# A change to a kernel

A Trainium2 kernel in raw Bass. Each change is traced through the code before it is run; then its result is given, and at the end why.

## The inputs

From the reference program:

~~~python
kernel_name = 'mk_gps_d1_gnn_r32_1caf4e'
~~~

The reference program's inputs, by name, type and shape:

~~~text
x: float32 [3125, 256]
src: int32 [50000]
dst: int32 [50000]
edge_attr_128: float32 [50000, 128]
L0_gnn_W_edge: float32 [128, 256]
L0_gnn_b_edge: float32 [256]
L0_gnn_W1: float32 [256, 256]
L0_gnn_b1: float32 [256]
L0_gnn_W2: float32 [256, 256]
L0_gnn_b2: float32 [256]
L0_gnn_eps: float32 []
L0_gnn_gamma: float32 [256]
L0_gnn_beta: float32 [256]
L0_mix_Wq: float32 [256, 256]
L0_mix_Wkv: float32 [512, 256]
L0_mix_Wproj: float32 [256, 256]
L0_mix_bproj: float32 [256]
L0_ffn_Wr: float32 [256, 8]
L0_ffn_br: float32 [8]
L0_ffn_ln_g: float32 [8, 256]
L0_ffn_ln_b: float32 [8, 256]
L0_ffn_W1: float32 [8, 256, 1024]
L0_ffn_b1: float32 [8, 1024]
L0_ffn_W2: float32 [8, 1024, 256]
L0_ffn_b2: float32 [8, 256]
~~~

## The kernel

This version passes the check below. Parts that the changes do not touch are left out, as marked.

~~~python
import concourse.bass as bass
from concourse import mybir
from contextlib import ExitStack
F32 = mybir.dt.float32
F32R = mybir.dt.float32r
I32 = mybir.dt.int32
ALU = mybir.AluOpType
ACT = mybir.ActivationFunctionType
AX = mybir.AxisListType
PE = mybir.EngineType.PE
DVE = mybir.EngineType.DVE
ACT_ENGINE = mybir.EngineType.Activation
POOL = mybir.EngineType.Pool
P = 128
NODES, DIM = 3125, 256
# ... lines 16 to 18 left out
HALVES = DIM // P
# ... lines 20 to 23 left out
GT = 6
GROUP = GT * P
GROUPS = -(-EDGES // GROUP)
TAIL = EDGES - (GROUPS - 1) * GROUP
PAIRS = GT // 2
# ... lines 29 to 59 left out
    def __init__(self, eng, sem, base=0):
        self.eng, self.sem, self.base, self.n = eng, sem, base, 0
# ... lines 62 to 65 left out
def build(nc, a, out):
    with ExitStack() as ctx:
        def sb(name, shape, dt=F32):
            return ctx.enter_context(nc.sbuf_tensor(name, shape, dt))
        def sem(name):
            return ctx.enter_context(nc.semaphore(name))
# ... lines 72 to 83 left out
        wts = sb("wts", [P, 10752])
        def view(t, lo, *dims):
            n = 1
            for d in dims:
                n *= d
            v = t[:, lo:lo + n]
            if len(dims) == 2:
                v = v.rearrange("p (a b) -> p a b", b=dims[1])
            if len(dims) == 3:
                v = v.rearrange("p (a b c) -> p a b c", b=dims[1], c=dims[2])
            return v
        ea = view(work, 0, 2, GT, EDGE_DIM)
        xg_work = view(work, 1536, 2, GT, DIM)
        xg = [xg_work[:, 0], xg_work[:, 1]]
        msg = view(work, 4608, 2, GT, DIM)
        onehot = view(work, 7680, 2, GT, P)
        table_stage = view(work, 1536, STAGES * CHUNK_TILES, DIM).rearrange("p (u t) d -> p u t d", u=STAGES)
        w_natural = view(work, 7168, 8, DIM)
        z1 = view(work, 0, 2, HALVES, COLS)
        y_cur = [view(work, o, HALVES, CHUNK_TILES * TILE) for o in (0, 1250, 5120, 6370, 7620)]
        ob = view(work, 6400, 2, 2 * CHUNK_TILES, P)
        oa = view(work, 0, 2, 2 * CHUNK_TILES, P)
        rt = view(work, 0, 6, TILES, EXPERTS)
        oh = work[:, 5120:5120 + 4 * CHUNK_TILES * LIST].rearrange("p (u s t c) -> p u s t c", u=2, s=2, t=CHUNK_TILES)
        tok = view(work, 0, TOKS, DIM)
        xeT = view(work, 1024, 2, HALVES, P)
        hid = view(work, 1536, 2, HIDDEN)
        ys = view(work, 3584, YS, DIM)
        raw = [wts[:, u * W_PIECE:(u + 1) * W_PIECE] for u in range(RAWS)]
        raw_hi = [nc.alloc_sbuf_tensor_at(f"raw_hi{u}", [P, W_PIECE], F32R, offset=wts_offset + 4 * (RAWS + u) * W_PIECE)
                  for u in range(RAWS)]
        raw_lo = [nc.alloc_sbuf_tensor_at(f"raw_lo{u}", [P, W_PIECE], F32R, offset=wts_offset + 4 * (2 * RAWS + u) * W_PIECE)
                  for u in range(RAWS)]
        bias = view(wts, 5376, 2, HIDDEN + DIM)
        wsplit = nc.alloc_sbuf_tensor_at("wsplit", [P, 2, 2 * W_COLS], F32R, offset=hT_offset)
        xeT_hi = nc.alloc_sbuf_tensor_at("xeT_hi", [P, 2, HALVES, P], F32R, offset=work_offset + 4 * 5120)
        xeT_lo = nc.alloc_sbuf_tensor_at("xeT_lo", [P, 2, HALVES, P], F32R, offset=work_offset + 4 * 5632)
        hidT_hi = nc.alloc_sbuf_tensor_at("hidT_hi", [P, HIDDEN // P, P], F32R, offset=work_offset + 4 * 6144)
        hidT_lo = nc.alloc_sbuf_tensor_at("hidT_lo", [P, HIDDEN // P, P], F32R, offset=work_offset + 4 * 7168)
        h_hi = nc.alloc_sbuf_tensor_at("h_hi", [P, 2, HALVES, COLS], F32R, offset=work_offset + 4 * 1792)
# ... lines 124 to 130 stand in the diff
        rel = early[0:GROUPS, 1536:1536 + GROUP]
        src_i = early[0:GROUPS, 2304:2304 + GROUP].bitcast(I32)
        src_f = early[0:GROUPS, 3072:3072 + GROUP]
        span = early[0:GROUPS, 3840:3840 + GROUP]
        qn = view(early, 2304, HALVES, COLS)
        dinv = view(early, 3200, 2, HALVES, COLS)
        relT = sb("relT", [P, GROUPS, GT])
        srcT = sb("srcT", [P, GROUPS, GT], I32)
        idx_cur = sb("idx_cur", [P, GT], I32)
        base_row = sb("base_row", [1, P], I32)
        miss_i = sb("miss_i", [1, 1], I32)
        gstat = sb("gstat", [GROUPS, 4])
        w_edge = sb("w_edge", [P, DIM])
        eaT = sb("eaT", [P, 2, GT, P])
        w1 = sb("w1", [P, HALVES, DIM])
        w2_offset = next_offset()
        w2 = sb("w2", [P, HALVES, DIM])
        w1_hi = sb("w1_hi", [P, HALVES, DIM], F32R)
        w1_lo = sb("w1_lo", [P, HALVES, DIM], F32R)
        w2_hi = sb("w2_hi", [P, HALVES, DIM], F32R)
        w2_lo = nc.alloc_sbuf_tensor_at("w2_lo", [P, HALVES, DIM], F32R, offset=w2_offset)
        wqT = sb("wqT", [P, HALVES, DIM])
        wkvT = sb("wkvT", [P, HALVES, 2 * DIM])
        wpT = sb("wpT", [P, HALVES, DIM])
        wr = sb("wr", [P, HALVES, EXPERTS])
        turn_route = sb("turn_route", [P, HALVES * (P + EXPERTS)])
        wc = turn_route[:, P:P + HALVES * EXPERTS].rearrange("p (h e) -> p h e", h=HALVES)
        wc_rows = sb("wc_rows", [P, HALVES, 2 * XROWS - EXPERTS])
        xw = sb("xw", [XROWS, SPLIT * TILE])
        br = sb("br", [P, EXPERTS])
        b_edge = sb("b_edge", [P, DIM])
        cvec = sb("cvec", [P, 5, HALVES])
# ... lines 163 to 171 left out
        ident = sb("ident", [P, P])
# ... lines 173 to 206 left out
        banks = ctx.enter_context(nc.psum_tensor("banks", [P, 8 * 512], F32))
        bank = [banks[:, i * 512:(i + 1) * 512] for i in range(8)]
# ... lines 209 to 220 left out
        xw_T = sem("xw_T")
        xw_scaled = sem("xw_scaled")
        top_ready = sem("top_ready")
        top_T = sem("top_T")
        miss_known = sem("miss_known")
        small_in = sem("small_in")
        ids_in = sem("ids_in")
        pool_chain = sem("pool_chain")
        pool_passed = sem("pool_passed")
        consts_made = sem("consts_made")
        dve_chain = sem("dve_chain")
        var_ready = sem("var_ready")
        sd_ready = sem("sd_ready")
        ln_ready = sem("ln_ready")
        xn_ready = sem("xn_ready")
        rows_ready = sem("rows_ready")
        rows_stored = [sem(f"rows_stored{i}") for i in range(STAGES)]
        ids_memset = sem("ids_memset")
        rel_ready = sem("rel_ready")
        ids_T = sem("ids_T")
        tables_ready = sem("tables_ready")
        wT_ready = sem("wT_ready")
        wT_copied = sem("wT_copied")
        ea_in = [sem(f"ea_in{u}") for u in range(2)]
        idx_ready = sem("idx_ready")
        h_zero = sem("h_zero")
        xg_in = [[sem(f"xg_in{u}_{q}") for q in range(PAIRS)] for u in range(NB)]
        eaT_ps = sem("eaT_ps")
        eaT_ready = sem("eaT_ready")
        e_ready = sem("e_ready")
        sums_done = sem("sums_done")
        msg_ready = sem("msg_ready")
# ... lines 253 to 260 stand in the diff
        mx_k = sem("mx_k")
        mx_q = sem("mx_q")
        mx_q_out = sem("mx_q_out")
        mx_qT = sem("mx_qT")
        mx_ctx = sem("mx_ctx")
        ctx_masked = sem("ctx_masked")
        attn_w_ps = sem("attn_w_ps")
        attn_w_copied = sem("attn_w_copied")
        den_ps = sem("den_ps")
        den_out = sem("den_out")
        den_inv = sem("den_inv")
        qn_ready = sem("qn_ready")
        ao_ps = sem("ao_ps")
        ao_ready = sem("ao_ready")
        pass_done = sem("pass_done")
        pass_tables = sem("pass_tables")
        pass_T = sem("pass_T")
        pass_begun = sem("pass_begun")
        edges_done = sem("edges_done")
        x_again = sem("x_again")
        w12_high = sem("w12_high")
        w12_low = sem("w12_low")
        h_high = sem("h_high")
        h_low = sem("h_low")
        z_low = sem("z_low")
        z1_ps = sem("z1_ps")
        z1_ready = sem("z1_ready")
        z2_ps = sem("z2_ps")
        z2_ready = sem("z2_ready")
        bn_sd = sem("bn_sd")
        bn_step = sem("bn_step")
        y_relu = sem("y_relu")
        y_sum = sem("y_sum")
# ... lines 294 to 347 left out
            v = nodes[:, :, c * CHUNK_TILES * TILE:(c + 1) * CHUNK_TILES * TILE]
            return v.rearrange("q h (p k) -> q h k p", k=CHUNK_TILES)
        def node_rows(dram, sbuf, c):
            d = dram[c * CHUNK_TILES * TILE:(c + 1) * CHUNK_TILES * TILE, :].rearrange("(p t) d -> p (t d)", p=TILE)
            sbuf = sbuf.rearrange("p t d -> p (t d)")
            return [(d[0:DMA_ROWS], sbuf[0:DMA_ROWS]), (d[DMA_ROWS:TILE], sbuf[DMA_ROWS:TILE])]
        def load_edges(sp, g, n, u, fresh):
            if not fresh:
                sp.wait_ge(eaT_ps, n - 1)
            rows = a["edge_attr_128"][bass.ds(g * GROUP, GROUP), :].rearrange("(p j) d -> p (j d)", j=GT)
            sp.dma_start(ea[:, u].rearrange("p j d -> p (j d)"), rows).then_inc(ea_in[u], 16)
        def load_tail(sp, n, u):
            sp.wait_ge(eaT_ps, n - 1)
            sp.dma_start(ea[0:TAIL, u, 0], a["edge_attr_128"][(GROUPS - 1) * GROUP:EDGES, :]).then_inc(ea_in[u], 16)
        def transpose_edges(pe, n, r, u, fresh=False, tiles=GT):
            pe.wait_ge(ea_in[u], 16 * (r + 1))
            if not fresh:
                pe.wait_ge(eaT_ready, n)
            for j in range(tiles):
                last = nc.tensor.transpose(bank[j // 3][:, (j % 3) * P:(j % 3 + 1) * P], ea[:, u, j], ident[:])
            return last
        def embed_edges(pe, n, u, fresh=False):
            pe.wait_ge(eaT_ready, n + 1)
            for q in range(PAIRS):
                if not fresh:
                    pe.wait_ge(sums_done, PAIRS * (n - 1) + q + 1)
                b = bank[2 + q]
                for k in range(2):
                    last = nc.tensor.matmul(b[:, k * DIM:(k + 1) * DIM], eaT[:, u, 2 * q + k], w_edge[:],
                                            start=True, stop=True)
                last.then_inc(e_ready, 1)
        def embed_tail(pe, n, u):
            pe.wait_ge(eaT_ready, n + 1)
# ... lines 381 to 411 stand in the diff
                act.wait_ge(e_ready, PAIRS * (n - 1 + alone))
            nc.scalar.copy(eaT[:, u].rearrange("p (b k) c -> p b (k c)", b=2), eaT_out).then_inc(eaT_ready, 1)
        def copy_tail(act, n, u):
            act.wait_ge(eaT_ps, n + 1)
            act.wait_ge(e_ready, PAIRS * (n - 1))
            nc.scalar.copy(eaT[:, u, 0], eaT_out[:, 0, 0:P]).then_inc(eaT_ready, 1)
        def relu_tail(act, n, u):
            act.wait_ge(sums_done, PAIRS * (n + 1))
            nc.scalar.activation(msg[:, u, 0], msg[:, u, 0], ACT.Relu).then_inc(msg_ready, PAIRS)
        def relu_messages(act, n, u):
            for q in range(PAIRS):
                act.wait_ge(sums_done, PAIRS * n + q + 1)
                nc.scalar.activation(msg[:, u, 2 * q:2 * q + 2], msg[:, u, 2 * q:2 * q + 2], ACT.Relu
                                     ).then_inc(msg_ready, 1)
        def mark_window(dve, g, u):
            nc.vector.tensor_tensor(onehot[:, u], iota_f[:].unsqueeze(1).to_broadcast([P, GT, P]),
                                    relT[:, bass.ds(g, 1)].rearrange("p a j -> p (a j)").unsqueeze(2).to_broadcast([P, GT, P]),
                                    ALU.is_equal).then_inc(onehot_ready, 1)
        def mark_from_psum(dve, g, u):
            dve.wait_ge(mx_ctx, g // 2)
            nc.vector.tensor_tensor(onehot[:, u], numbers.unsqueeze(1).to_broadcast([P, GT, P]),
                                    relT[:, g].unsqueeze(2).to_broadcast([P, GT, P]), ALU.is_equal).then_inc(onehot_ready, 1)
        def mark_tail(dve, u):
            nc.vector.tensor_scalar(onehot[:, u, 0], iota_f[:], relT[:, GROUPS - 1, 0:1], None, ALU.is_equal
                                    ).then_inc(onehot_ready, 1)
        def add_tail(dve, n, r, b, u):
            dve.wait_ge(e_ready, PAIRS * (n + 1))
            dve.wait_ge(xg_in[b][0], 32 * r + 16)
            nc.vector.tensor_tensor(msg[:, u, 0], bank[2][:, 0:DIM], xg[b][:, 0], ALU.add).then_inc(sums_done, PAIRS)
        def add_nodes(dve, n, r, b, u):
            for q in range(PAIRS):
                dve.wait_ge(e_ready, PAIRS * n + q + 1)
                dve.wait_ge(xg_in[b][q], 32 * (r + 1))
                nc.vector.tensor_tensor(msg[:, u, 2 * q:2 * q + 2],
# ... lines 446 to 457 stand in the diff
        def rounds_of(b):
            return len(range(b, GROUPS, NB))
        def raw_piece(i):
            e, q = i // W_PIECES, i % W_PIECES
            first = HALVES * HIDDEN // W_PIECE
            if q < first:
                k, c = q * W_PIECE // HIDDEN, q * W_PIECE % HIDDEN
                return a["L0_ffn_W1"][e][k * P:(k + 1) * P, c:c + W_PIECE], raw[i % RAWS]
            rows = W_PIECE // DIM * P
            return (a["L0_ffn_W2"][e][(q - first) * rows:(q - first + 1) * rows, :].rearrange("(c p) d -> p c d", p=P),
                    raw[i % RAWS].rearrange("p (c d) -> p c d", d=DIM))
        def load_raw(sp, i):
            if i >= RAWS:
                sp.wait_ge(raw_low, i - RAWS + 1)
            d, s = raw_piece(i)
            sp.dma_start(s, d).then_inc(raw_in[i % RAWS], 16)
        def store_split(sp, i):
            e, lo = i // W_PIECES, i % W_PIECES * W_PIECE
            sp.wait_ge(raw_low, i + 1)
            sp.dma_start(split_table[e, :, lo:lo + W_PIECE], raw_hi[i % RAWS][:].bitcast(F32)).then_inc(split_stored[i % RAWS], 16)
            sp.dma_start(split_table[e, :, W_COLS + lo:W_COLS + lo + W_PIECE], raw_lo[i % RAWS][:].bitcast(F32)).then_inc(split_stored[i % RAWS], 16)
        def round_high(act, i):
            act.wait_ge(raw_in[i % RAWS], 16 * (i // RAWS + 1))
            if i >= RAWS:
                act.wait_ge(split_stored[i % RAWS], 32 * (i // RAWS))
            nc.scalar.copy(raw_hi[i % RAWS][:], raw[i % RAWS]).then_inc(raw_high, 1)
        def round_low(dve, i):
            dve.wait_ge(raw_high, i + 1)
            if i >= RAWS:
                dve.wait_ge(split_stored[i % RAWS], 32 * (i // RAWS))
            nc.vector.tensor_tensor(raw_lo[i % RAWS][:], raw[i % RAWS], raw_hi[i % RAWS][:].bitcast(F32), ALU.subtract
                                    ).then_inc(raw_low, 1)
# ... lines 490 to 609 left out
        def _(pool):
# ... lines 611 to 615 left out
            step(nc.gpsimd.memset(ident[:], 0.0))
            nc.gpsimd.affine_select(out=ident[:], in_=ident[:], compare_op=ALU.not_equal, fill=1.0, base=0,
# ... lines 618 to 621 left out
            nc.gpsimd.tensor_copy(turn_route[:, 0:P], ident[:]).then_inc(consts_made, 1)
            nc.gpsimd.tensor_copy(turn_route[:, P + HALVES * EXPERTS:], ident[:]).then_inc(consts_made, 1)
# ... lines 624 to 637 left out
            for n in range(GROUPS):
                rows, tiles = (P, GT) if n < GROUPS - 1 else (TAIL, 1)
                if n >= NB:
                    pool.wait_ge(sums_done, PAIRS * (n - NB + 1))
# ... lines 642 to 647 left out
            with pool.If(again > 0):
                with pool.Fori(0, WINDOWS) as w:
                    with pool.Fori(0, GROUPS) as g:
                        m = w * GROUPS + g
                        pool.wait_ge(sums_done, PAIRS * (m + GROUPS))
                        for q in range(PAIRS):
# ... lines 654 to 658 left out
                        for j in range(GT):
# ... lines 660 to 713 left out
        def _(pe):
# ... lines 715 to 718 left out
            def x_transpose(c):
                pe.wait_ge(xn_ready, CHUNK_TILES * (c + 1))
                pe.wait_ge(xT_copied, 3 * c)
                for k in range(CHUNK_TILES):
                    for h in range(HALVES):
                        o = ((k % 2) * HALVES + h) * TILE
                        last = nc.tensor.transpose(bank[k // 2][:, o:o + TILE],
                                                   xs[0:TILE, c * CHUNK_TILES + k, h * P:(h + 1) * P], ident[0:TILE, 0:TILE])
# ... lines 727 to 745 left out
            nc.tensor.transpose(bank[6][0:1, 0:GROUPS], gstat[:, 0:1], ident[0:GROUPS, 0:GROUPS])
            for j in range(GT):
                nc.tensor.transpose(bank[4][:, j * GROUPS:(j + 1) * GROUPS], rel[:, j:GROUP:GT], ident[0:GROUPS, 0:GROUPS])
            nc.tensor.transpose(bank[4][:, GT * GROUPS:(GT + 1) * GROUPS], rel[:, 0:P], ident[0:GROUPS, 0:GROUPS])
            for j in range(GT):
                nc.tensor.transpose(bank[5][:, j * GROUPS:(j + 1) * GROUPS], src_f[:, j:GROUP:GT], ident[0:GROUPS, 0:GROUPS])
            nc.tensor.transpose(bank[5][:, GT * GROUPS:(GT + 1) * GROUPS], src_f[:, 0:P], ident[0:GROUPS, 0:GROUPS]).then_inc(ids_T, 1)
# ... lines 753 to 759 left out
            for rb in range(8):
                for k in range(HALVES):
# ... lines 762 to 767 left out
                    last = nc.tensor.transpose(o, w_natural[:, rb, k * P:(k + 1) * P], ident[:])
# ... lines 769 to 773 left out
            def transpose_group(n):
                transpose_edges(pe, n, n // 2, n % 2, n == 0, GT if n < GROUPS - 1 else 1).then_inc(eaT_ps, 1)
# ... lines 776 to 800 left out
            def context_transpose():
                pe.wait_ge(ctx_masked, 4)
                pe.wait_ge(mx_qT, TILES)
                for h in range(HALVES):
                    last = nc.tensor.transpose(bank[6][:, h * P:(h + 1) * P], ctx_m[:, h], ident[:])
                last.then_inc(attn_w_ps, 1)
            def attn_weights():
                pe.wait_ge(attn_w_copied, 1)
                for h in range(HALVES):
                    last = nc.tensor.matmul(bank[7][:, h * DIM:(h + 1) * DIM], ctxT[:, h], wpT[:, h], start=True, stop=True)
                last.then_inc(attn_w_ps, 1)
            def attn_den(c):
                if c == 0:
                    pe.wait_ge(attn_w_copied, 2)
                    pe.wait_ge(mx_qT, TILES)
                if c >= 1:
                    pe.wait_ge(den_out, 2 * c)
                if c >= 2:
                    pe.wait_ge(ao_ready, 2 * c - 2)
                for h in range(HALVES):
                    last = nc.tensor.matmul(bank[6 + h][:, 0:COLS], ksum_m[:, h], qT[:, h, c * COLS:(c + 1) * COLS],
                                            start=True, stop=True)
                last.then_inc(den_ps, 1)
            def attn_out(c):
                pe.wait_ge(qn_ready, c + 1)
                pe.wait_ge(den_out, 2 * min(c + 2, COL_CHUNKS))
                if c >= 1:
                    pe.wait_ge(ao_ready, 2 * c)
                for o in range(HALVES):
                    for h in range(HALVES):
                        last = nc.tensor.matmul(bank[6 + o][:, 0:COLS], attn_w[:, h, o * P:(o + 1) * P], qn[:, h],
                                                start=(h == 0), stop=(h == 1))
                    last.then_inc(ao_ps, 1)
            pe.wait_ge(xT_copied, 3 * CHUNKS)
            transpose_group(0)
# ... lines 836 to 843 stand in the diff
                    embed_edges(pe, n, n % 2, n == 0)
                else:
                    embed_tail(pe, n, n % 2)
                if n == 0:
                    pe.wait_ge(top_ready, 1)
                    nc.tensor.transpose(bank[6][0:1, 0:GROUPS], gstat[:, 1:2], ident[0:GROUPS, 0:GROUPS]).then_inc(top_T, 1)
                if n == DEN0:
                    attn_weights()
                if n >= 1:
                    aggregate(pe, n - 1, (n - 1) % 2, n == 1)
                if n < 2 * TILES:
                    if n % 2 == 0:
                        mix_kv(n // 2)
                    else:
                        mix_q(n // 2)
                        mix_context(n // 2)
                if n == 2 * TILES:
                    context_transpose()
                if n >= DEN0 and (n - DEN0) % 2 == 0 and (n - DEN0) // 2 < COL_CHUNKS:
# ... lines 863 to 871 stand in the diff
                for j in range(GT):
                    nc.tensor.transpose(bank[4][:, j * GROUPS:(j + 1) * GROUPS], rel[:, j:GROUP:GT], ident[0:GROUPS, 0:GROUPS])
                nc.tensor.transpose(bank[4][:, GT * GROUPS:(GT + 1) * GROUPS], rel[:, 0:P], ident[0:GROUPS, 0:GROUPS]).then_inc(pass_T, 1)
                pe.wait_ge(pass_done, 1)
                with pe.Fori(0, WINDOWS) as w:
                    with pe.Fori(0, GROUPS) as g:
                        n = (w + 1) * GROUPS + g
# ... lines 879 to 885 stand in the diff
            def mlp1_first():
                for o in range(HALVES):
                    for k in range(HALVES):
                        last = nc.tensor.matmul(bank[o][:, 0:COLS], w1[:, k, o * P:(o + 1) * P], hT[:, k, 0:COLS],
                                                start=(k == 0), stop=(k == 1))
                    last.then_inc(z1_ps, 1)
            def mlp1(c, u):
                pe.wait_ge(w12_low, 2)
                pe.wait_ge(h_low, c)
                for o in range(HALVES):
                    pe.wait_ge(z1_ready, 2 * (c - 1) + o + 1)
                    for k in range(HALVES):
                        for m, (w, h) in enumerate(((w1_hi, h_hi), (w1_lo, h_hi), (w1_hi, h_lo))):
                            last = nc.tensor.matmul(bank[o][:, 0:COLS], w[:, k, o * P:(o + 1) * P], h[:, u, k],
                                                    start=(k == 0 and m == 0), stop=(k == 1 and m == 2))
                    last.then_inc(z1_ps, 1)
            def mlp2(c, u):
                pe.wait_ge(w12_low, 2)
                for o in range(HALVES):
                    if c >= 1:
                        pe.wait_ge(z2_ready, 2 * (c - 1) + o + 1)
                    for k in range(HALVES):
                        pe.wait_ge(z_low, 2 * c + k + 1)
                        for m, (w, z) in enumerate(((w2_hi, z_hi), (w2_lo, z_hi), (w2_hi, z_lo))):
                            last = nc.tensor.matmul(bank[2 + o][:, 0:COLS], w[:, k, o * P:(o + 1) * P], z[:, u, k],
                                                    start=(k == 0 and m == 0), stop=(k == 1 and m == 2))
                    last.then_inc(z2_ps, 1)
            mlp1_first()
            for c in range(1, COL_CHUNKS):
                mlp1(c, c % 2)
                mlp2(c - 1, (c - 1) % 2)
                if c == 2:
                    attn_out(COL_CHUNKS - 1)
            mlp2(COL_CHUNKS - 1, (COL_CHUNKS - 1) % 2)
            for k in range(SPLIT):
                last = nc.tensor.transpose(bank[7][0:TILE, k * XROWS:(k + 1) * XROWS], xw[:, k * TILE:(k + 1) * TILE],
                                           ident[0:XROWS, 0:XROWS])
# ... lines 923 to 964 left out
            def slot_transpose(j, u, r, fresh):
# ... lines 966 to 968 left out
                for k in range(HALVES):
                    last = nc.tensor.transpose(bank[0][:, k * P:(k + 1) * P], tok[:, u, k * P:(k + 1) * P], ident[:])
# ... lines 971 to 985 left out
            def slot_hidden_transpose(j, u, fresh):
                for c in range(2):
# ... lines 988 to 990 left out
                    for k in range(4):
                        last = nc.tensor.transpose(bank[3 + c][:, k * P:(k + 1) * P],
                                                   hid[:, u, (4 * c + k) * P:(4 * c + k + 1) * P], ident[:])
# ... lines 994 to 1045 left out
        def _(act):
# ... lines 1047 to 1061 left out
            def copy_xT(c):
                act.wait_ge(xT_ps, c + 1)
                for b, m in enumerate((2, 2, 1)):
                    t = c * CHUNK_TILES + 2 * b
                    nc.scalar.copy(qT[:, :, t * TILE:(t + m) * TILE].rearrange("p h (m c) -> p h m c", m=m),
# ... lines 1067 to 1075 left out
            nc.scalar.copy(wqT[:], bank[3][:].rearrange("p (k c) -> p k c", k=2)).then_inc(wT_copied, 1)
            for k in range(2):
                nc.scalar.copy(wkvT[:, k], bank[4 + k][:]).then_inc(wT_copied, 1)
            nc.scalar.copy(wpT[:], bank[6][:].rearrange("p (k c) -> p k c", k=2)).then_inc(wT_copied, 1)
# ... lines 1080 to 1083 left out
            def mix_kv(t):
# ... lines 1085 to 1090 left out
                nc.scalar.copy(v_t[0:TILE, :, 0:P], bank[6][0:TILE, DIM:2 * DIM].rearrange("p (h c) -> p h c", h=HALVES)
# ... lines 1092 to 1098 left out
            def copy_context():
                act.wait_ge(attn_w_ps, 1)
                nc.scalar.copy(ctxT[:], bank[6][:, 0:HALVES * P].rearrange("p (h c) -> p h c", h=HALVES)
                               ).then_inc(attn_w_copied, 1)
            def copy_attn_w():
                act.wait_ge(attn_w_ps, 2)
                nc.scalar.copy(attn_w[:], bank[7][:].rearrange("p (h c) -> p h c", h=2)).then_inc(attn_w_copied, 1)
            def attn_den(c):
                act.wait_ge(den_ps, c + 1)
                if c >= 2:
                    act.wait_ge(qn_ready, c - 1)
                for h in range(HALVES):
                    nc.scalar.activation(dinv[:, c % 2, h], bank[6 + h][:, 0:COLS],
                                         ACT.Identity, bias=tiny[:]).then_inc(den_out, 1)
            def attn_bias(c):
                for o in range(HALVES):
                    act.wait_ge(ao_ps, 2 * c + o + 1)
                    nc.scalar.activation(qT[:, o, c * COLS:(c + 1) * COLS], bank[6 + o][:, 0:COLS], ACT.Identity,
                                         bias=cvec[:, BPROJ, o:o + 1]).then_inc(ao_ready, 1)
            def copy_group(n):
                if n < GROUPS - 1:
                    copy_edges(act, n, n % 2, n < 2)
                else:
                    copy_tail(act, n, n % 2)
            copy_group(0)
            act.wait_ge(xw_done, CHUNKS)
            nc.scalar.copy(xw[:], bank[7][0:XROWS, 0:SPLIT * TILE]).then_inc(xw_copied, 1)
            for n in range(GROUPS):
                if n + 1 < GROUPS:
                    copy_group(n + 1)
                if 1 <= n <= 2 * TILES:
                    if n % 2 == 1:
                        mix_kv(n // 2)
                    else:
                        mix_q(n // 2 - 1)
                if n == DEN0:
                    copy_attn_w()
                if n > DEN0 and (n - DEN0 - 1) % 2 == 0 and (n - DEN0 - 1) // 2 < COL_CHUNKS:
# ... lines 1137 to 1144 stand in the diff
                    relu_tail(act, n, n % 2)
                if n == 2 * TILES:
                    act.wait_ge(consts_in, CONST_DMAS * 16)
                    copy_context()
                if n >= 2:
                    round_high(act, n - 2)
                if n == 4:
                    act.wait_ge(weights_in, WEIGHT_DMAS * 16)
# ... lines 1153 to 1159 stand in the diff
                    with act.Fori(0, GROUPS) as g:
# ... lines 1161 to 1167 stand in the diff
                if c == 1:
                    act.wait_ge(edges_done, 1)
                if c >= 3:
                    act.wait_ge(z1_ps, 2 * (c - 2) + 2)
                nc.scalar.copy(h_hi[:, u], hT[:, :, c * COLS:(c + 1) * COLS]).then_inc(h_high, 1)
            def mlp1(c, u):
                for o in range(HALVES):
                    act.wait_ge(z1_ps, 2 * c + o + 1)
                    if c >= 2:
                        act.wait_ge(z_low, 2 * (c - 2) + o + 1)
                    nc.scalar.activation(z1[:, u, o], bank[o][:, 0:COLS], ACT.Relu, bias=cvec[:, B1, o:o + 1]
                                         ).then_inc(z1_ready, 1)
            def mlp2(c):
                for o in range(HALVES):
                    act.wait_ge(z2_ps, 2 * c + o + 1)
                    nc.scalar.activation(hT[:, o, c * COLS:(c + 1) * COLS], bank[2 + o][:, 0:COLS], ACT.Identity,
                                         bias=cvec[:, B2, o:o + 1]).then_inc(z2_ready, 1)
            high_h(1, 1)
            mlp1(0, 0)
            for c in range(1, COL_CHUNKS):
                if c + 1 < COL_CHUNKS:
                    high_h(c + 1, (c + 1) % 2)
                mlp1(c, c % 2)
                mlp2(c - 1)
                if c == 2:
                    attn_bias(COL_CHUNKS - 1)
            mlp2(COL_CHUNKS - 1)
            act.wait_ge(bn_step, 1)
            nc.scalar.activation(bns[:, 1], bns[:, 0], ACT.Sqrt).then_inc(bn_sd, 1)
            act.wait_ge(bn_step, 2)
            for c in range(CHUNKS):
                for o in range(HALVES):
# ... lines 1200 to 1235 left out
            def slot_copy(j, fresh):
                for c in range(2):
# ... lines 1238 to 1240 left out
                    nc.scalar.copy(hidT_hi[:, 4 * c:4 * c + 4], bank[3 + c][:].rearrange("p (k c) -> p k c", k=4)
                                   ).then_inc(hidT_high, 1)
            def slot_high(j, u, fresh):
# ... lines 1244 to 1246 left out
                nc.scalar.copy(xeT_hi[:, u], xeT[:, u]).then_inc(xe_hi, 1)
# ... lines 1248 to 1279 left out
        def _(dve):
# ... lines 1281 to 1332 left out
            tail = slice((GT + 1) * GROUPS - 1, (GT + 1) * GROUPS)
            nc.vector.tensor_copy(srcT[:], bank[5][:, 0:GT * GROUPS].rearrange("p (j g) -> p g j", j=GT)
                                  ).then_inc(tables_ready, 1)
            nc.vector.tensor_copy(relT[:], bank[4][:, 0:GT * GROUPS].rearrange("p (j g) -> p g j", j=GT)
# ... lines 1337 to 1356 left out
            def mix_h(t):
                if t >= 2:
                    dve.wait_ge(agg_read, 2 * t - 3)
# ... lines 1360 to 1371 left out
                nc.vector.scalar_tensor_tensor(out=k_t[0:TILE], in0=ek[0:TILE], scalar=1.0, in1=bank[6][0:TILE, 0:DIM],
                                               op0=ALU.min, op1=ALU.add).then_inc(mx_k, 1)
            def mix_q(t):
                dve.wait_ge(mx_q_out, 2 * t + 2)
                nc.vector.scalar_tensor_tensor(out=qT[:, :, t * TILE:(t + 1) * TILE], in0=eq[:], scalar=1.0, in1=by_half(bank[6]),
                                               op0=ALU.min, op1=ALU.add).then_inc(mx_qT, 1)
            def mask_context():
                dve.wait_ge(mx_ctx, TILES)
                for h in range(HALVES):
                    c = bank[7][:, h * (P + 2):h * (P + 2) + P + 1]
                    nc.vector.tensor_tensor(ctx_m[:, h], c[:, 0:P], blocks[:], ALU.mult).then_inc(ctx_masked, 1)
                    nc.vector.tensor_scalar(ksum_m[:, h], blocks[:], c[:, P:P + 1], None, ALU.mult
                                            ).then_inc(ctx_masked, 1)
            def attn_inverse(c, k):
                n = COLS // 2
                d = dinv[:, c % 2, k // 2, k % 2 * n:(k % 2 + 1) * n]
                dve.wait_ge(den_out, 2 * c + 2)
                nc.vector.reciprocal(d, d).then_inc(den_inv, 1)
            def attn_norm(c):
                dve.wait_ge(den_inv, PIECES * (c + 1))
                if c >= 1:
                    dve.wait_ge(ao_ps, 2 * c)
                nc.vector.scalar_tensor_tensor(out=qn, in0=dinv[:, c % 2], scalar=1e6,
                                               in1=qT[:, :, c * COLS:(c + 1) * COLS],
                                               op0=ALU.min, op1=ALU.mult).then_inc(qn_ready, 1)
            def windows_from(g):
                return nc.values_load_multi_w_load_instructions(base_row[0:1, g:g + GT], engines=(DVE,), min_val=0,
                                                                max_val=NODES - 1)[1]
            dve.wait_ge(h_zero, 1)
            h_group(0)
            for n in range(GROUPS):
                if n + 1 < GROUPS:
                    h_group(n + 1)
# ... lines 1405 to 1412 stand in the diff
                    mark_window(dve, n, n % 2)
                else:
                    if n == 2:
                        dve.wait_ge(mx_ctx, 1)
                        step(nc.vector.tensor_copy(numbers, iota_f[:]))
                    mark_from_psum(dve, n, n % 2)
                if n % 2 == 1 and n < 2 * TILES:
                    mix_k(n // 2)
                if n == 2 * TILES:
                    mask_context()
                c, late = (n - DEN0 - 1) // 2, (n - DEN0 - 1) % 2
                if 0 <= c < COL_CHUNKS and not last:
                    attn_inverse(c, 2 * late)
                if last:
                    add_tail(dve, n, n // NB, n % NB, n % 2)
                else:
                    add_nodes(dve, n, n // NB, n % NB, n % 2)
                if n % 2 == 0 and 2 <= n <= 2 * TILES:
                    mix_q(n // 2 - 1)
                if n >= 1 and (n - 1) % GT == 0:
                    starts = windows_from(n - 1)
                if n >= 3:
                    round_low(dve, n - 3)
                if n == 5:
                    dve.wait_ge(w12_high, 1)
                    nc.vector.tensor_tensor(w1_lo[:], w1[:], w1_hi[:].bitcast(F32), ALU.subtract).then_inc(w12_low, 1)
                if n == 7:
                    dve.wait_ge(w12_high, 2)
                    nc.vector.tensor_tensor(w2_lo[:], w2[:], w2_hi[:].bitcast(F32), ALU.subtract).then_inc(w12_low, 1)
                if 0 <= c < COL_CHUNKS and not last:
                    attn_inverse(c, 2 * late + 1)
                    if late:
                        attn_norm(c)
            for n in range(GROUPS - 2, GROUPS):
                add_window(dve, n, starts[n % GT], TILES)
            round_low(dve, SPLITS - 1)
            again = dve.value_load(miss_i[0:1, 0:1], min_val=0, max_val=1)
            with dve.If(again > 0):
                nc.vector.tensor_scalar(rel, rel, float(WINDOW), None, ALU.is_ge).then_inc(pass_tables, 1)
                dve.wait_ge(pass_tables, 1)
                nc.vector.scalar_tensor_tensor(out=rel, in0=dst_f, scalar=float(4 * FAR), in1=rel,
                                               op0=ALU.add, op1=ALU.mult).then_inc(pass_tables, 1)
                dve.wait_ge(pass_tables, 2)
                nc.vector.tensor_scalar(rel, rel, float(4 * FAR), None, ALU.subtract).then_inc(pass_tables, 1)
                dve.wait_ge(pass_tables, 3)
                dve.wait_ge(pass_T, 1)
                nc.vector.tensor_copy(relT[:, 0:GROUPS - 1],
                                      bank[4][:, 0:GT * GROUPS].rearrange("p (j g) -> p g j", j=GT)[:, 0:GROUPS - 1]
                                      ).then_inc(pass_tables, 1)
                nc.vector.memset(relT[:, GROUPS - 1], -4.0 * FAR).then_inc(pass_tables, 1)
                dve.wait_ge(pass_tables, 5)
                nc.vector.tensor_copy(relT[:, GROUPS - 1, 0:1], bank[4][:, (GT + 1) * GROUPS - 1:(GT + 1) * GROUPS]
                                      ).then_inc(pass_done, 1)
                with dve.Fori(0, WINDOWS) as w:
                    dve.wait_ge(pass_done, w + 1)
                    dve.sem_inc(pass_begun, 1)
                    with dve.Fori(0, GROUPS) as g:
# ... lines 1470 to 1472 left out
                        add_window(dve, n, w * WINDOW, TILES)
                    nc.vector.tensor_scalar(relT[:], relT[:], float(WINDOW), None, ALU.subtract).then_inc(pass_done, 1)
                dve.wait_ge(agg_read, (WINDOWS + 1) * GROUPS)
            with dve.Else():
                dve.nop()
            dve.wait_ge(agg_read, GROUPS)
# ... lines 1479 to 1731 left out
~~~

## The check

Each version is built for the chip and then run in the instruction-level simulator with its race detector on. The run must end, and the outputs must be finite and agree with the reference within bounds. A version can fail by a data race, a semaphore race, a deadlock, NaN or inf, wrong values, a read of memory that it has not written, or a refusal by the build. The simulator fills memory that was never written with NaN and refuses most reads of bytes that still belong to an earlier tile. The race detector takes semaphore waits and drains, with what follows from them, as order. Queue order serves between TensorE's matmuls and transposes, except in the row-tile case below; on another engine it does not order a compute instruction's write after an earlier compute instruction's read, whatever the distance. It also counts as data races, when nothing orders them, two engines on one PSUM bank and 32-partition quadrant, reads included; two matmuls from different row tiles of one tiling mode into one bank and quadrant; and two Pool instructions in which different Q7 cores both read or both write the same 16 partitions, the cores being counted from each operand's start partition. A wait on an engine's compute instruction covers its earlier compute instructions. Most reads of SBUF or PSUM bytes last written under another tensor's name are refused, padding included.

## Change 1, to the kernel above

~~~diff
--- before.py
+++ after.py
@@ -124,7 +124,6 @@
         h_lo = nc.alloc_sbuf_tensor_at("h_lo", [P, 2, HALVES, COLS], F32R, offset=work_offset + 4 * 3584)
         z_hi = nc.alloc_sbuf_tensor_at("z_hi", [P, 2, HALVES, COLS], F32R, offset=work_offset + 4 * 5376)
         z_lo = nc.alloc_sbuf_tensor_at("z_lo", [P, 2, HALVES, COLS], F32R, offset=work_offset + 4 * 7168)
-        agg = view(wts, 5120, DIM)
         early = wts[:, 5376:]
         dst_i = early[0:GROUPS, 0:GROUP].bitcast(I32)
         dst_f = early[0:GROUPS, 768:768 + GROUP]
@@ -253,8 +252,6 @@
         onehot_ready = sem("onehot_ready")
         agg_ready = sem("agg_ready")
         agg_read = sem("agg_read")
-        agg_copied = sem("agg_copied")
-        agg_T = sem("agg_T")
         mx_h = sem("mx_h")
         mx_kv = sem("mx_kv")
         mx_kv_out = sem("mx_kv_out")
@@ -381,31 +378,24 @@
             pe.wait_ge(sums_done, PAIRS * n)
             nc.tensor.matmul(bank[2][:, 0:DIM], eaT[:, u, 0], w_edge[:], start=True, stop=True).then_inc(e_ready, PAIRS)
         def aggregate_tail(pe, n, u):
-            pe.wait_ge(agg_copied, n)
             pe.wait_ge(agg_read, n)
             pe.wait_ge(onehot_ready, n + 1)
             pe.wait_ge(msg_ready, PAIRS * (n + 1))
-            nc.tensor.matmul(bank[5][:, 0:DIM], onehot[:, u, 0], msg[:, u, 0], start=True, stop=True).then_inc(agg_ready, 1)
+            for h in range(HALVES):
+                last = nc.tensor.matmul(bank[5][:, h * P:(h + 1) * P], msg[:, u, 0, h * P:(h + 1) * P], onehot[:, u, 0],
+                                        start=True, stop=True)
+            last.then_inc(agg_ready, 1)
         def aggregate(pe, n, u, fresh=False):
             if not fresh:
-                pe.wait_ge(agg_copied, n)
                 pe.wait_ge(agg_read, n)
             pe.wait_ge(onehot_ready, n + 1)
-            for j in range(GT):
-                if j % 2 == 0:
-                    pe.wait_ge(msg_ready, PAIRS * n + j // 2 + 1)
-                last = nc.tensor.matmul(bank[5][:, 0:DIM], onehot[:, u, j], msg[:, u, j], start=(j == 0), stop=(j == GT - 1))
+            for h in range(HALVES):
+                for j in range(GT):
+                    if h == 0 and j % 2 == 0:
+                        pe.wait_ge(msg_ready, PAIRS * n + j // 2 + 1)
+                    last = nc.tensor.matmul(bank[5][:, h * P:(h + 1) * P], msg[:, u, j, h * P:(h + 1) * P], onehot[:, u, j],
+                                            start=(j == 0), stop=(j == GT - 1))
             last.then_inc(agg_ready, 1)
-        def turn_window(pe, n):
-            pe.wait_ge(agg_copied, n + 1)
-            pe.wait_ge(agg_read, n)
-            for h in range(HALVES):
-                last = nc.tensor.transpose(bank[5][:, DIM + h * P:DIM + (h + 1) * P], agg[:, h * P:(h + 1) * P], ident[:])
-            last.then_inc(agg_T, 1)
-        def copy_window(act, n):
-            act.wait_ge(agg_ready, n + 1)
-            act.wait_ge(agg_T, n)
-            nc.scalar.copy(agg, bank[5][:, 0:DIM]).then_inc(agg_copied, 1)
         def copy_edges(act, n, u, fresh, alone=0):
             act.wait_ge(eaT_ps, n + 1)
             if not fresh:
@@ -446,12 +436,12 @@
                                         bank[2 + q][:].rearrange("p (k c) -> p k c", k=2),
                                         xg[b][:, 2 * q:2 * q + 2], ALU.add).then_inc(sums_done, 1)
         def add_window(dve, n, start, mixed, fresh=False):
-            dve.wait_ge(agg_T, n + 1)
+            dve.wait_ge(agg_ready, n + 1)
             if not fresh:
                 dve.wait_ge(agg_read, n)
             dve.wait_ge(mx_h, mixed)
             w = hT[:, :, bass.ds(start, WINDOW)]
-            nc.vector.tensor_tensor(w, bank[5][:, DIM:2 * DIM].rearrange("p (h c) -> p h c", h=HALVES),
+            nc.vector.tensor_tensor(w, bank[5][:, 0:DIM].rearrange("p (h c) -> p h c", h=HALVES),
                                     w, ALU.add).then_inc(agg_read, 1)
         def mixed_by(n):
             return min(TILES, n // 2 + 1)
@@ -836,8 +826,6 @@
             x_route(4)
             pe.wait_ge(wT_copied, 4)
             for n in range(GROUPS):
-                if n >= 2:
-                    turn_window(pe, n - 2)
                 if n + 1 < GROUPS:
                     transpose_group(n + 1)
                 if n < GROUPS - 1:
@@ -863,9 +851,7 @@
                     attn_den((n - DEN0) // 2)
                 if n >= DEN0 + 3 and (n - DEN0 - 3) % 2 == 0:
                     attn_out((n - DEN0 - 3) // 2)
-            turn_window(pe, GROUPS - 2)
             aggregate_tail(pe, GROUPS - 1, (GROUPS - 1) % 2)
-            turn_window(pe, GROUPS - 1)
             again = pe.value_load(miss_i[0:1, 0:1], min_val=0, max_val=1)
             with pe.If(again > 0):
                 pe.wait_ge(pass_tables, 3)
@@ -879,7 +865,6 @@
                         transpose_edges(pe, n, n - GROUPS + GROUPS // 2, 0).then_inc(eaT_ps, 1)
                         embed_edges(pe, n, 0)
                         aggregate(pe, n, 0)
-                        turn_window(pe, n)
             with pe.Else():
                 pe.nop()
             pe.wait_ge(edges_done, 1)
@@ -1137,8 +1122,6 @@
                     attn_den((n - DEN0 - 1) // 2)
                 if n >= DEN0 + 4 and (n - DEN0 - 4) % 2 == 0:
                     attn_bias((n - DEN0 - 4) // 2)
-                if n >= 1:
-                    copy_window(act, n - 1)
                 if n < GROUPS - 1:
                     relu_messages(act, n, n % 2)
                 else:
@@ -1153,7 +1136,6 @@
                     nc.scalar.copy(w1_hi[:], w1[:]).then_inc(w12_high, 1)
                 if n == 6:
                     nc.scalar.copy(w2_hi[:], w2[:]).then_inc(w12_high, 1)
-            copy_window(act, GROUPS - 1)
             again = act.value_load(miss_i[0:1, 0:1], min_val=0, max_val=1)
             with act.If(again > 0):
                 with act.Fori(0, WINDOWS) as w:
@@ -1161,7 +1143,6 @@
                         n = (w + 1) * GROUPS + g
                         copy_edges(act, n, 0, False, 1)
                         relu_messages(act, n, 0)
-                        copy_window(act, n)
             with act.Else():
                 act.nop()
             def high_h(c, u):
@@ -1405,8 +1386,6 @@
                 last = n == GROUPS - 1
                 if n >= 2:
                     add_window(dve, n - 2, starts[(n - 2) % GT], mixed_by(n + 1), n == 2)
-                if n >= 2:
-                    dve.wait_ge(agg_ready, n - 1)
                 if last:
                     mark_tail(dve, n % 2)
                 elif n < 2 or n > 2 * TILES:
~~~

### Trace

1. The diff, in order.
- `agg = view(wts, 5120, DIM)` is removed, an SBUF staging view of 256 columns.
- Semaphores `agg_copied` and `agg_T` are removed.
- `aggregate_tail` and `aggregate` lose the `agg_copied` wait. Each half h now issues matmuls with `msg` as stationary and `onehot` as moving, into `bank[5][:, h*P:(h+1)*P]`.
- `turn_window` (PE) and `copy_window` (ACT) are removed.
- `add_window` (DVE) waits `agg_ready, n + 1` in place of `agg_T`, and reads `bank[5][:, 0:DIM]` in place of `DIM:2*DIM`.
- The PE calls of `turn_window` go: loop, end, pass. The ACT calls of `copy_window` go: loop, end, pass.
- DVE drops the separate `agg_ready, n - 1` wait before the marks.

2. Does the product have the right orientation? A matmul gives `lhsT.T @ rhs`, by the Trainium skill on TensorE. Before, `onehot.T @ msg` gave [window, dim], and a transpose of each half put dim on partitions and window columns at `DIM + h*P`. Now `msg[:, u, j, h*P:(h+1)*P]` is [128 edges, 128 dims] and `onehot[:, u, j]` is [128 edges, 128 columns], so the result is [128 dims, 128 columns] for half h. `add_window` rearranges `"p (h c) -> p h c"`, so c is the window column and h the half, which matches `hT[:, :, window]`. Same values and same f32 operands. M=128 and N=128 are legal.

3. Do two accumulation groups in bank 5 destroy each other? With h=0, j runs 0 to 5 with start at j=0 and stop at j=5. Only then does h=1 start at j=0. The Trainium skill on PSUM says a starting matmul clears the bits over the whole 2 KiB bank, but not the data. Group h=0 is complete by then and receives no later addition. Group h=1 overwrites columns 128 to 255 at its own start, then adds. The groups are not open at once. The tail has one start/stop matmul per half, with the same result.

4. Are the message waits enough for h=1? In h=0, j=0, 2, 4 wait `msg_ready` 3n+1, 3n+2, 3n+3. All three are met before h=1 begins on the same queue. `agg_ready` rises on the h=1, j=5 matmul; the skill states that matmuls complete in program order, so that increment covers both halves. Closed.

5. Can PE write bank 5 while DVE reads it? `aggregate(n)` waits `agg_read, n`, meaning windows 0 to n-1 are read.
- First trip: PE n=1 calls `aggregate(0)` with fresh. Earlier readers of bank 5 are the DVE copies to `srcT` and the ACT copy `wkvT[:, k], bank[4 + k]`. `pe.wait_ge(wT_copied, 4)` precedes the loop and covers the ACT reader. The wait between the `srcT` copies and the weight transposes is in omitted lines, which are not altered.
- PE n=2: `aggregate(1)` waits `agg_read` 1, from DVE n=2 `add_window(0)`.
- Middle, PE n=30: `aggregate(29)` waits `agg_read` 29, given by DVE n=30 `add_window(28)`.
- Last: `aggregate_tail` waits `agg_read, GROUPS-1`, given after the DVE loop by `add_window(GROUPS-2)`.
In the edge loop ACT formerly also read this bank; now it does not. PE and DVE alternate through `agg_ready` and `agg_read`.

6. Does the alternation lock up? DVE n=2 `add_window(0)` needs `agg_ready` 1, from PE n=1. PE n=2 `aggregate(1)` needs `agg_read` 1, `onehot_ready` 2 and `msg_ready` 6. Marks and sums for group 1 are at DVE n=1, and the relus at ACT n=1. All are earlier. At the end, `add_window(GROUPS-2)` needs `agg_ready` GROUPS-1, from PE's last loop trip; the tail matmul follows; `add_window(GROUPS-1)` needs `agg_ready` GROUPS. The old text already held `agg_read, n` in `aggregate`, so each new dependency is a subset of the old chain. No cycle.

7. Are `onehot` and `msg` buffers still protected on reuse? At DVE trip n, slot n%2 was read by `aggregate(n-2)`. The removed wait was `agg_ready, n - 1`. `add_window(n-2)` now waits `agg_ready, (n-2)+1`, the same value, just before the mark on the same queue, and runs for every n >= 2. `add_nodes` follows it. ACT relu waits `sums_done`, so it inherits that. For n=2 and n=GROUPS-1 the values are 1 and GROUPS-2. Closed.

8. Which orders hung on `agg_copied` for PE? It told PE that ACT had reached `copy_window`, hence had done its earlier reads. Banks 0 and 1 are guarded by `eaT_ready, n`. At PE trip n the old waits reached only ACT trip n-1. ACT's bank 6 reads for `mix_kv(t)` come at trip 2t+1, while PE's next bank 6 write is also at trip 2t+1, so the old waits never covered that pair. The `mix_*` waits are in omitted, untouched lines. Attention has its own: `den_out`, `ao_ready`, `attn_w_copied`.

9. Could `mark_from_psum` now meet PE in the bank of `numbers`? Its definition is not printed. If that bank is the context bank, mark(2t+1) waits only `mx_ctx` t, and context t is written at PE trip 2t+1. The old chain tied that PE trip only to `add_window(2t-1)`, which precedes the mark, so it never closed this pair either. The K operand from `mix_k(t)`, issued after mark(2t+1), is what the context consumes. Nothing removed carried this order.

10. Which orders hung on `copy_window` for ACT? It waited `agg_ready` n at trip n. What follows in the trip is `relu_messages(n)`, held by `sums_done`, and `round_high(n-2)`, held by `raw_in` and `split_stored`. The `sums_done` of trip n implies `e_ready` of group n, so PE is past `aggregate(n-2)`, and DVE is past `add_window(n-2)`. `copy_edges` has its own `eaT_ps` and `e_ready`. After the loop, `high_h(1, 1)` waits `edges_done`, and so does PE; DVE waits `agg_read, GROUPS` first. Overwrites of `work` stay behind the last matmul.

11. The conditional pass: PE does transpose, embed, `aggregate(n)` with `agg_read, n`. DVE `add_window` waits `agg_ready, n+1` before the next mark. ACT no longer copies. Counts continue from GROUPS. The three omitted DVE lines there are untouched.

12. Are there new operand or memory hazards? `add_window` still has one PSUM input and one SBUF input. `bank[5][:, 0:DIM]` is written in full before `agg_ready`. Tail rows past TAIL take part in the contraction exactly as before, all 128 rows of the same two tiles, so the finiteness of the terms is unchanged. No printed line left over names `agg`, `agg_copied` or `agg_T`.

13. Forecast: no fault was found. The riskiest access is the DVE read of `bank[5][:, 0:DIM]` between PE windows; `dve.wait_ge(agg_ready, n + 1)` and `pe.wait_ge(agg_read, n)` close it. The remaining doubt lies in omitted lines that could have leaned on the dropped waits. A pass is expected.

Verdict before the run: it passes the check (chance of passing: 88 in 100).

### Result

The version passed the check. It also gave the right result on a Trainium2 chip.

## Why change 1 passed

A near version failed with a data race:

~~~text
PsumBankConflict: PSUM bank conflict (core 0): DVE READ(banks) and the earlier PE WRITE(banks) both use PSUM bank 5, partitions 0-31, and nothing orders them: the earlier instruction is PE instruction #184 and engine DVE is only synchronized with PE instructions through #178.
Prior Instruction I-2729 :  PE Matmult out=[dt.float32@banks_set+2560:[[4096, 128], [1, 256]]] in=[dt.float32@work_set+7424:[[9216, 128], [1, 256]], dt.float32@work_set+9088:[[9216, 128], [1, 128]]] start_tensor_calc=False stop_tensor_calc=True tile_size=(128, 128) tile_position=(0, 0)  update:S[agg_ready]++1
[cut]
~~~

From that version to this one (the hunks that bear on the fault; 9 others are left out):

~~~diff
--- before.py
+++ after.py
@@ -382,28 +379,22 @@
             nc.tensor.matmul(bank[2][:, 0:DIM], eaT[:, u, 0], w_edge[:], start=True, stop=True).then_inc(e_ready, PAIRS)
         def aggregate_tail(pe, n, u):
-            pe.wait_ge(agg_copied, n)
             pe.wait_ge(agg_read, n)
             pe.wait_ge(onehot_ready, n + 1)
             pe.wait_ge(msg_ready, PAIRS * (n + 1))
-            nc.tensor.matmul(bank[5][:, 0:DIM], onehot[:, u, 0], msg[:, u, 0], start=True, stop=True).then_inc(agg_ready, 1)
+            for h in range(HALVES):
+                last = nc.tensor.matmul(bank[5][:, h * P:(h + 1) * P], msg[:, u, 0, h * P:(h + 1) * P], onehot[:, u, 0],
+                                        start=True, stop=True)
+            last.then_inc(agg_ready, 1)
         def aggregate(pe, n, u, fresh=False):
             if not fresh:
-                pe.wait_ge(agg_copied, n)
+                pe.wait_ge(agg_read, n)
             pe.wait_ge(onehot_ready, n + 1)
-            for j in range(GT):
-                if j % 2 == 0:
-                    pe.wait_ge(msg_ready, PAIRS * n + j // 2 + 1)
-                last = nc.tensor.matmul(bank[5][:, 0:DIM], onehot[:, u, j], msg[:, u, j], start=(j == 0), stop=(j == GT - 1))
+            for h in range(HALVES):
+                for j in range(GT):
+                    if h == 0 and j % 2 == 0:
+                        pe.wait_ge(msg_ready, PAIRS * n + j // 2 + 1)
+                    last = nc.tensor.matmul(bank[5][:, h * P:(h + 1) * P], msg[:, u, j, h * P:(h + 1) * P], onehot[:, u, j],
+                                            start=(j == 0), stop=(j == GT - 1))
             last.then_inc(agg_ready, 1)
-        def turn_window(pe, n):
-            pe.wait_ge(agg_copied, n + 1)
-            pe.wait_ge(agg_read, n)
-            for h in range(HALVES):
-                last = nc.tensor.transpose(bank[5][:, DIM + h * P:DIM + (h + 1) * P], agg[:, h * P:(h + 1) * P], ident[:])
-            last.then_inc(agg_T, 1)
-        def copy_window(act, n):
-            act.wait_ge(agg_ready, n + 1)
-            act.wait_ge(agg_T, n)
-            nc.scalar.copy(agg, bank[5][:, 0:DIM]).then_inc(agg_copied, 1)
         def copy_edges(act, n, u, fresh, alone=0):
             act.wait_ge(eaT_ps, n + 1)
@@ -446,10 +437,10 @@
                                         xg[b][:, 2 * q:2 * q + 2], ALU.add).then_inc(sums_done, 1)
         def add_window(dve, n, start, mixed, fresh=False):
-            dve.wait_ge(agg_T, n + 1)
+            dve.wait_ge(agg_ready, n + 1)
             if not fresh:
                 dve.wait_ge(agg_read, n)
             dve.wait_ge(mx_h, mixed)
             w = hT[:, :, bass.ds(start, WINDOW)]
-            nc.vector.tensor_tensor(w, bank[5][:, DIM:2 * DIM].rearrange("p (h c) -> p h c", h=HALVES),
+            nc.vector.tensor_tensor(w, bank[5][:, 0:DIM].rearrange("p (h c) -> p h c", h=HALVES),
                                     w, ALU.add).then_inc(agg_read, 1)
         def mixed_by(n):
@@ -847,6 +838,4 @@
                 if n == DEN0:
                     attn_weights()
-                if n >= 2:
-                    turn_window(pe, n - 2)
                 if n >= 1:
                     aggregate(pe, n - 1, (n - 1) % 2, n == 1)
~~~

The easiest break was bank 5, which PE could fill for one window while DVE still reads another. The order now runs both ways. `dve.wait_ge(agg_ready, n + 1)` holds each read until the last matmul of its window. `pe.wait_ge(agg_read, n)` in `aggregate` holds the next window's matmuls until the earlier reads end.

To guard bank 5, the near version's `aggregate` waited only `agg_copied, n`, an ACT copy; its `onehot_ready` and `msg_ready` waits reach only DVE work that precedes that `add_window`. PE could then write columns 0 to 255 of bank 5 (offset 2560 = 5 × 512, 256 wide) while DVE's `add_window` read columns 256 to 511. DVE's wait was `agg_T`, raised by the transposes of `turn_window`, just before the next `aggregate` in that loop. The message fits: DVE is synchronized through #178, and the six matmuls after it end at #184, which raises `agg_ready`. It does not name the DVE instruction; `add_window` is the likely one.

Disjoint columns do not help. The message counts the bank and partitions 0-31, and the Trainium skill on PSUM says the same of bank and quadrant. The kernel before the change already had `agg_read, n` in `aggregate`.

The swap of operands is sound: msg.T @ onehot gives dims by window columns directly, and group h=0 closes before h=1 starts.

The trace in hindsight. The forecast was right. Step 5 decided it, with the alternation of `agg_ready` and `agg_read`; the near version shows the second half is needed. Steps 3 and 4 settle the two groups in one bank and the message waits. Step 10's list of what follows in an ACT trip is incomplete: `copy_context` and the `w1_hi` and `w2_hi` copies also follow. `copy_context` waits on `attn_w_ps`, and `w1_hi` on `weights_in`.

Steps 5, 8, 9 and 11 leaned partly on left-out lines: the set-up of bank 5, the `mix_*` waits, the definition of `numbers`, and three DVE lines of the pass. The simulator pass shows no race there in what it ran; the correct chip result is separate evidence.

To carry over. When a staging copy and its semaphores are removed around a PSUM bank, check that the next writer waits for the last reader of the whole bank, even at other columns, and that the reader waits for the last matmul.
